# A change to a kernel

A Trainium2 kernel in Tile for eight cores. Each change is traced through the code before it is run; then its result is given, and at the end why.

## The inputs

From the reference program:

~~~python
kernel_name = 'mk_seq_postln_d1_jaxref_r4_92e410'
~~~

The reference program's inputs, by name, type and shape, before any split over the cores:

~~~text
L0_attn_inputs: bfloat16 [4, 2048, 256]
L0_attn_Wq: bfloat16 [256, 256]
L0_attn_bq: bfloat16 [256]
L0_attn_Wk: bfloat16 [256, 256]
L0_attn_bk: bfloat16 [256]
L0_attn_Wv: bfloat16 [256, 256]
L0_attn_bv: bfloat16 [256]
L0_attn_Wo: bfloat16 [256, 256]
L0_attn_bo: bfloat16 [256]
L0_ffn_w_gate: bfloat16 [704, 256]
L0_ffn_w_up: bfloat16 [704, 256]
L0_ffn_w_down: bfloat16 [256, 704]
~~~

## The kernel

This version passes the check below.

~~~python
import numpy as np
import ml_dtypes
import concourse.bass as bass
from concourse import mybir
from concourse.masks import make_identity
BF = mybir.dt.bfloat16
F32 = mybir.dt.float32
I32 = mybir.dt.int32
I16 = mybir.dt.int16
AF = mybir.ActivationFunctionType
OP = mybir.AluOpType
AX = mybir.AxisListType
D = 256
S = 2048
NH = 16
HD = 16
NF = 704
NKB = 16
QTOK = 1024
CHUNKS = [4, 2, 1, 1]
TIE = 1.0 + 2.0 ** -21
def input_shard_spec():
    return {"L0_attn_inputs": (("core_a", "core_b"), None, None)}
def _split3(v):
    hi = float(np.float32(ml_dtypes.bfloat16(v)))
    mid = float(np.float32(ml_dtypes.bfloat16(v - hi)))
    lo = float(np.float32(ml_dtypes.bfloat16(v - hi - mid)))
    return hi, mid, lo
def kernel(tc, ins, outs):
    nc = tc.nc
    x_d = ins["L0_attn_inputs"]
    out_d = outs[0]
    pid = nc.partition_id()
    half = pid % 2
    with tc.sbuf_pool(name="const", bufs=1) as cp, \
            tc.sbuf_pool(name="work", bufs=2) as wp, \
            tc.sbuf_pool(name="work1", bufs=1) as w1, \
            tc.sbuf_pool(name="pexp", bufs=5) as pp:
        ident = cp.tile([128, 128], BF, name="ident")
        make_identity(nc, ident[:])
        x_sb = cp.tile([128, 16, D], BF, name="x_sb")
        xr = x_d[0, :, :].rearrange("(t p) d -> p t d", p=128)
        w_raw = {nm: cp.tile([128, 2, D], BF, name="r" + nm) for nm in ("Wk", "Wq", "Wv", "Wo")}
        brow = cp.tile([1, 4, D], BF, name="brow")
        def ld_w(eng, nm):
            eng.dma_start(out=w_raw[nm][:], in_=ins["L0_attn_" + nm][:, :].rearrange("(k p) n -> p k n", p=128))
        def ld_x(eng, i):
            eng.dma_start(out=x_sb[:, 4 * i:4 * i + 4, :], in_=xr[:, 4 * i:4 * i + 4, :])
        ld_x(nc.sync, 0)
        ld_w(nc.scalar, "Wk")
        ld_x(nc.sync, 1)
        ld_w(nc.scalar, "Wq")
        ld_x(nc.sync, 2)
        ld_x(nc.scalar, 3)
        for i, nm in enumerate(("bq", "bk", "bv", "bo")):
            (nc.sync if i % 2 else nc.scalar).dma_start(out=brow[:, i, :], in_=ins["L0_attn_" + nm][:].rearrange("(o n) -> o n", o=1))
        ld_w(nc.sync, "Wv")
        ld_w(nc.sync, "Wo")
        xres = cp.tile([128, 8, D], BF, name="xres")
        nc.sync.dma_start(out=xres[:], in_=x_d[0, bass.ds(half * QTOK, QTOK), :].rearrange("(t p) d -> p t d", p=128))
        wg_raw = cp.tile([128, 6, D], BF, name="wg_raw")
        wu_raw = cp.tile([128, 6, D], BF, name="wu_raw")
        wd_raw = cp.tile([128, 2, NF], BF, name="wd_raw")
        for t, nm in ((wg_raw, "L0_ffn_w_gate"), (wu_raw, "L0_ffn_w_up")):
            nc.sync.dma_start(out=t[:, 0:5, :], in_=ins[nm][0:640, :].rearrange("(t p) d -> p t d", p=128))
            nc.sync.dma_start(out=t[0:64, 5, :], in_=ins[nm][640:704, :])
        nc.sync.dma_start(out=wd_raw[:], in_=ins["L0_ffn_w_down"][:, :].rearrange("(t p) d -> p t d", p=128))
        U32 = mybir.dt.uint32
        pos = cp.tile([128, S], BF, name="pos")
        biasK = cp.tile([128, NH, 32], BF, name="biasK")
        biasQ = cp.tile([128, NH, 32], BF, name="biasQ")
        wkp = cp.tile([128, 2, NH, 32], BF, name="wkp")
        wqp = cp.tile([128, 2, NH, 32], BF, name="wqp")
        bvz = cp.tile([128, 2, D], BF, name="bvz")
        ones1 = cp.tile([128, 128], BF, name="ones1")
        zer = cp.tile([128, 512], BF, name="zer")
        vA = cp.tile([128, NKB, NH, 17], BF, name="vA")
        two = cp.tile([1, 8], I32, name="two")
        nc.vector.memset(pos[:], 0.0)
        nc.vector.memset(wkp[:], 0.0)
        nc.vector.memset(pos[0:1, :].bitcast(U32), 0x3F803F80)
        nc.vector.memset(biasK[:], 0.0)
        nc.vector.memset(biasK[32:33, :, 16:19], 1.0)
        nc.vector.memset(biasK[64:65, :, 19:22], 1.0)
        nc.vector.memset(wqp[:], 0.0)
        nc.vector.memset(biasQ[:], 0.0)
        nc.gpsimd.iota(two[:], [[-1, 8]], base=127, channel_multiplier=0)
        nc.gpsimd.iota(pos[32:33, :], [[128, 16], [0, 128]], base=-1920, channel_multiplier=0,
                       allow_small_or_imprecise_dtypes=True)
        nc.gpsimd.iota(pos[64:65, :], [[0, 16], [1, 128]], base=-127, channel_multiplier=0,
                       allow_small_or_imprecise_dtypes=True)
        nc.gpsimd.memset(ones1[:], 0.0)
        nc.gpsimd.memset(ones1[0:1, :], 1.0)
        nc.gpsimd.memset(bvz[:], 0.0)
        nc.gpsimd.memset(zer[:], 0.0)
        nc.gpsimd.memset(vA[:, :, :, 16], 1.0)
        nc.vector.tensor_scalar(two[:], two[:], 23, None, OP.logical_shift_left)
        p2b = two[:].bitcast(F32).unsqueeze(2).to_broadcast([1, 8, 2])
        bq_v = biasQ[0:1].rearrange("p (m e) j -> p m e j", e=2)
        for j, c in enumerate(_split3(2.0 ** -0.5)):
            nc.vector.tensor_scalar(bq_v[:, :, 0, 16 + j:20 + j:3], p2b, c, None, OP.mult)
        nc.vector.tensor_scalar(bq_v[:, :, 1, 16:20:3], p2b, 0.5, None, OP.mult)
        hv = lambda ap: ap.rearrange("p (h d) -> p h d", d=HD)
        for k in range(2):
            nc.vector.tensor_copy(wkp[:, k, :, 0:16], hv(w_raw["Wk"][:, k, :]))
        for k in range(2):
            nc.vector.tensor_scalar(wqp[:, k, :, 0:16], hv(w_raw["Wq"][:, k, :]), 0.25, None, OP.mult)
        nc.vector.tensor_scalar(biasQ[0:1, :, 0:16], hv(brow[:, 0, :]), 0.25, None, OP.mult)
        nc.vector.tensor_copy(biasK[0:1, :, 0:16], hv(brow[:, 1, :]))
        nc.vector.tensor_copy(bvz[0:1, :, :], brow[:, 2:4, :])
        xT = cp.tile([128, 2, S], BF, name="xT")
        kT = cp.tile([128, 4, S], BF, name="kT")
        qT = cp.tile([128, 4, QTOK], BF, name="qT")
        def evac(i, out, in_):
            if i % 2 == 0:
                nc.vector.tensor_copy(out, in_)
            else:
                nc.scalar.copy(out, in_)
        ofs = nc.tensor.partition_id() % 2 * QTOK
        def k_unit(pool, Q, n, ei, tag):
            ps = pool.tile([128, 512], F32, name="kps", tag=tag)
            lw = wkp[:].rearrange("p k (q h) j -> p k q (h j)", q=4)
            lb = biasK[:].rearrange("p (q h) j -> p q (h j)", q=4)
            for k in range(2):
                nc.tensor.matmul(ps[:], lw[:, k, Q, :], xT[:, k, 512 * n:512 * n + 512], start=(k == 0), stop=False)
            nc.tensor.matmul(ps[:], lb[:, Q, :], pos[:, 512 * n:512 * n + 512], start=False, stop=True)
            evac(ei, kT[:, Q, 512 * n:512 * n + 512], ps[:])
        def q_unit(pool, Q, n, ei, tag):
            ps = pool.tile([128, 512], F32, name="qps", tag=tag)
            lw = wqp[:].rearrange("p k (q h) j -> p k q (h j)", q=4)
            lb = biasQ[:].rearrange("p (q h) j -> p q (h j)", q=4)
            for k in range(2):
                nc.tensor.matmul(ps[:], lw[:, k, Q, :], xT[:, k, bass.ds(ofs + 512 * n, 512)], start=(k == 0), stop=False)
            nc.tensor.matmul(ps[:], lb[:, Q, :], pos[:, 0:512], start=False, stop=True)
            evac(ei, qT[:, Q, 512 * n:512 * n + 512], ps[:])
        def v_unit(pool, n, ei, tag):
            ps = pool.tile([128, 2, D], F32, name="vps", tag=tag)
            for j in range(2):
                kb = 2 * n + j
                for k in range(2):
                    nc.tensor.matmul(ps[:, j, :], xT[:, k, 128 * kb:128 * kb + 128], w_raw["Wv"][:, k, :], start=(k == 0), stop=False)
                nc.tensor.matmul(ps[:, j, :], ones1[:], bvz[:, 0, :], start=False, stop=True)
            evac(ei, vA[:, 2 * n:2 * n + 2, :, 0:16], ps[:].rearrange("p t (h d) -> p t h d", d=HD))
        with tc.psum_pool(name="pro", bufs=8) as pro:
            for n in range(4):
                tp = pro.tile([128, 2, 512], BF, name="tp", tag="pro")
                for k in range(2):
                    for t in range(4):
                        nc.tensor.transpose(tp[:, k, 128 * t:128 * t + 128], x_sb[:, 4 * n + t, 128 * k:128 * k + 128], ident[:])
                evac(n, xT[:, :, 512 * n:512 * n + 512], tp[:])
                if n == 0:
                    k_unit(pro, 0, 0, 1, "pro")
            q_unit(pro, 0, 0, 0, "pro")
            k_unit(pro, 0, 1, 1, "pro")
        def quant(src, dst, F, exact, np_=128):
            G = F // 16
            dt, it = (F32, I32) if exact else (BF, I16)
            v3 = lambda ap: ap.rearrange("p (g e) -> p g e", e=16)
            am = wp.tile([128, 44], F32, name="am", tag="am")
            rc = wp.tile([128, 44], F32, name="rc", tag="rc")
            nc.vector.tensor_reduce(am[0:np_, 0:G], v3(src), AX.X, OP.max, apply_absolute_value=True)
            nc.vector.tensor_scalar(am[0:np_, 0:G], am[0:np_, 0:G], TIE / 6.0, TIE * 1e-12, OP.mult, OP.max)
            nc.vector.reciprocal(rc[0:np_, 0:G], am[0:np_, 0:G])
            bc = lambda t: t[0:np_, 0:G].unsqueeze(2).to_broadcast([np_, G, 16])
            sfx = "f" if exact else "b"
            xn = wp.tile([128, NF], dt, name="xn", tag="xn" + sfx)
            cc = wp.tile([128, NF], dt, name="cc", tag="cc" + sfx)
            xa, ca = xn[0:np_, 0:F], cc[0:np_, 0:F]
            nc.vector.tensor_tensor(v3(xa), v3(src), bc(rc), OP.mult)
            nc.vector.tensor_scalar(ca.bitcast(it), xa.bitcast(it), 0x7F800000 if exact else 0x7F80, None, OP.bitwise_and)
            nc.vector.tensor_scalar(ca, ca, 1.0, 1.5 * 2.0 ** 22 if exact else 96.0, OP.max, OP.mult)
            nc.vector.tensor_tensor(xa, xa, ca, OP.add)
            nc.vector.tensor_tensor(xa, xa, ca, OP.subtract)
            nc.vector.tensor_tensor(v3(dst), v3(xa), bc(am), OP.mult)
        wgT = cp.tile([128, 2, NF], BF, name="wgT")
        wuT = cp.tile([128, 2, NF], BF, name="wuT")
        wdT = cp.tile([128, 6, D], BF, name="wdT")
        l_all = cp.tile([128, 128], F32, name="l_all")
        res = cp.tile([128, 8, D], BF, name="res")
        out_v = out_d[:, :, :].rearrange("b s d -> (b s) d").rearrange("(r t p) d -> p r t d", p=128, t=8)
        with tc.psum_pool(name="sps", bufs=2, reuse_waits="tile") as sps, \
                tc.psum_pool(name="pvp", bufs=1, reuse_waits="tile") as pvp, \
                tc.psum_pool(name="mps", bufs=1, reuse_waits="tile") as mps:
            def weights():
                for raw, dst in ((wg_raw, wgT), (wu_raw, wuT)):
                    for t in range(6):
                        np_ = 128 if t < 5 else 64
                        qd = wp.tile([128, D], BF, name="wq8", tag="wq8")
                        quant(raw[0:np_, t, :], qd[0:np_, :], D, True, np_)
                        tp = mps.tile([128, 2, 128], BF, name="wtp", tag="m")
                        for k in range(2):
                            nc.tensor.transpose(tp[:, k, 0:np_], qd[0:np_, 128 * k:128 * k + 128], ident[0:np_, 0:np_])
                        nc.vector.tensor_copy(dst[:, :, 128 * t:128 * t + np_], tp[:, :, 0:np_])
                        yield
                for t in range(2):
                    qd = wp.tile([128, NF], BF, name="wq9", tag="wq9")
                    quant(wd_raw[:, t, :], qd[:], NF, True)
                    tp = mps.tile([128, 6, 128], BF, name="wtp2", tag="m")
                    for k in range(6):
                        c = 128 if k < 5 else 64
                        nc.tensor.transpose(tp[0:c, k, :], qd[:, 128 * k:128 * k + c], ident[:])
                    nc.vector.tensor_copy(wdT[:, 0:5, 128 * t:128 * t + 128], tp[:, 0:5, :])
                    nc.vector.tensor_copy(wdT[0:64, 5, 128 * t:128 * t + 128], tp[0:64, 5, :])
                    yield
            ctx_tiles = {}
            def attention(qt0, nq, bg):
                W = 128 * nq
                kpb = 512 // W
                ctx = cp.tile([128, nq, D], BF, name="ctx", tag=f"ctx{qt0}")
                ctx_tiles[qt0] = ctx
                banks = [(Q, jb, g) for Q in range(4) for jb in range(NKB // kpb) for g in range(4)]
                groups = [banks[i:i + 3] for i in range(0, len(banks), 3)]
                pend = []
                state = {}
                def pv_group(grp, P):
                    for s, (Q, jb, g) in enumerate(grp):
                        if Q not in state:
                            pv = pvp.tile([128, 4, nq, 17], F32, name="pv", tag="pv")
                            state[Q] = pv
                            nc.tensor.matmul(pv[:].rearrange("p a b c -> p (a b c)"), zer[:, 0:128], zer[:, 0:4 * nq * 17],
                                             start=True, stop=False, skip_group_check=True)
                        pv = state[Q]
                        for j in range(kpb):
                            kb = jb * kpb + j
                            for t in range(nq):
                                nc.tensor.matmul(pv[:, g, t, :], P[:, s, j * W + 128 * t:j * W + 128 * t + 128],
                                                 vA[:, kb, 4 * Q + g, :], start=False, stop=(kb == NKB - 1), skip_group_check=True)
                        if jb == NKB // kpb - 1 and g == 3:
                            ls = l_all[:, 16 * qt0 + Q * 4 * nq:16 * qt0 + (Q + 1) * 4 * nq]
                            ls3 = ls.rearrange("p (g t) -> p g t", g=4)
                            nc.vector.tensor_copy(ls3, pv[:, :, :, 16])
                            rl = wp.tile([128, 16], F32, name="rl", tag="rl")
                            nc.vector.reciprocal(rl[:, 0:4 * nq], ls)
                            r4 = rl[:, 0:4 * nq].rearrange("p (g t) -> p g t", g=4)
                            for t in range(nq):
                                nc.vector.tensor_tensor(
                                    ctx[:, t, 64 * Q:64 * Q + 64].rearrange("p (g d) -> p g d", d=16),
                                    pv[:, :, t, 0:16], r4[:, :, t].unsqueeze(2).to_broadcast([128, 4, 16]), OP.mult)
                for gi, grp in enumerate(groups):
                    sp = sps.tile([128, 3, 512], F32, name="sp", tag="s")
                    for s, (Q, jb, g) in enumerate(grp):
                        for j in range(kpb):
                            kb = jb * kpb + j
                            nc.tensor.matmul(sp[:, s, j * W:(j + 1) * W], kT[32 * g:32 * g + 32, Q, 128 * kb:128 * kb + 128],
                                             qT[32 * g:32 * g + 32, Q, 128 * qt0:128 * qt0 + W], start=True, stop=True)
                    P = pp.tile([128, 3, 512], BF, name="P", tag="P")
                    n = len(grp)
                    nc.scalar.activation(P[:, 0:n, :], sp[:, 0:n, :], AF.Exp)
                    pend.append((grp, P))
                    if len(pend) > 2:
                        pv_group(*pend.pop(0))
                    bg(gi)
                for a in pend:
                    pv_group(*a)
            def rsqrt(var, out, n):
                a = wp.tile([128, 4], F32, name="nwa", tag="nwa")
                b = wp.tile([128, 4], F32, name="nwb", tag="nwb")
                a, b = a[:, 0:n], b[:, 0:n]
                nc.vector.tensor_scalar(a, var, 1e-5, None, OP.add)
                nc.vector.tensor_scalar(b.bitcast(I32), a.bitcast(I32), 1, None, OP.logical_shift_right)
                nc.vector.tensor_scalar(out.bitcast(I32), b.bitcast(I32), -1.0, float(0x5F3759DF), OP.mult, OP.add)
                for _ in range(3):
                    nc.vector.tensor_tensor(b, out, out, OP.mult)
                    nc.vector.scalar_tensor_tensor(b, b, -0.5, a, OP.mult, OP.mult)
                    nc.vector.scalar_tensor_tensor(out, b, 1.5, out, OP.add, OP.mult)
            def layernorm(src, dst, n):
                mv = wp.tile([128, 4, 2], F32, name="mv", tag="mv")
                for t in range(n):
                    st = wp.tile([128, 6], F32, name="st", tag="st")
                    nc.vector.bn_stats(st[:], src[t])
                    nc.vector.bn_aggr(mv[:, t, :], st[:])
                rs = wp.tile([128, 4], F32, name="rs", tag="rs")
                rsqrt(mv[:, 0:n, 1], rs[:, 0:n], n)
                for t in range(n):
                    nc.vector.tensor_scalar(dst[t], src[t], mv[:, t, 0:1], rs[:, t:t + 1], OP.subtract, OP.mult)
            def post(qt0, nq):
                ctx = ctx_tiles[qt0]
                xs = w1.tile([128, 4, D], F32, name="xs", tag="xs")
                x1 = w1.tile([128, 4, D], F32, name="x1", tag="x1")
                for t in range(nq):
                    tp = mps.tile([128, 2, 128], BF, name="ctp", tag="m")
                    for k in range(2):
                        nc.tensor.transpose(tp[:, k, :], ctx[:, t, 128 * k:128 * k + 128], ident[:])
                    cT = wp.tile([128, 2, 128], BF, name="cT", tag="cT")
                    nc.vector.tensor_copy(cT[:], tp[:])
                    ps = mps.tile([128, D], F32, name="ops", tag="m")
                    for k in range(2):
                        nc.tensor.matmul(ps[:], cT[:, k, :], w_raw["Wo"][:, k, :], start=(k == 0), stop=False)
                    nc.tensor.matmul(ps[:], ones1[:], bvz[:, 1, :], start=False, stop=True)
                    nc.vector.tensor_tensor(xs[:, t, :], ps[:], xres[:, qt0 + t, :], OP.add)
                    yield
                layernorm([xs[:, t, :] for t in range(nq)], [x1[:, t, :] for t in range(nq)], nq)
                yield
                ys = w1.tile([128, 4, D], F32, name="ys", tag="ys")
                for t in range(nq):
                    xq = wp.tile([128, D], BF, name="xq", tag="xq")
                    quant(x1[:, t, :], xq[:], D, False)
                    tp = mps.tile([128, 2, 128], BF, name="xtp", tag="m")
                    for k in range(2):
                        nc.tensor.transpose(tp[:, k, :], xq[:, 128 * k:128 * k + 128], ident[:])
                    xqT = wp.tile([128, 2, 128], BF, name="xqT", tag="xqT")
                    nc.vector.tensor_copy(xqT[:], tp[:])
                    yield
                    hh = wp.tile([128, NF], BF, name="hh", tag="hh")
                    for c in range(2):
                        cs = slice(352 * c, 352 * c + 352)
                        gp = mps.tile([128, 352], F32, name="gp", tag="m")
                        for k in range(2):
                            nc.tensor.matmul(gp[:], xqT[:, k, :], wgT[:, k, cs], start=(k == 0), stop=(k == 1))
                        th = wp.tile([128, 352], F32, name="th", tag="th")
                        nc.scalar.activation(th[:], gp[:], AF.Tanh, scale=0.5)
                        sg = wp.tile([128, 352], F32, name="sg", tag="sg")
                        nc.vector.scalar_tensor_tensor(sg[:], th[:], 1.0, gp[:], OP.add, OP.mult)
                        up = mps.tile([128, 352], F32, name="up", tag="m")
                        for k in range(2):
                            nc.tensor.matmul(up[:], xqT[:, k, :], wuT[:, k, cs], start=(k == 0), stop=(k == 1))
                        nc.vector.scalar_tensor_tensor(hh[:, cs], sg[:], 0.5, up[:], OP.mult, OP.mult)
                        yield
                    hq = wp.tile([128, NF], BF, name="hq", tag="hq")
                    quant(hh[:], hq[:], NF, False)
                    yield
                    tp = mps.tile([128, 6, 128], BF, name="htp", tag="m")
                    for k in range(6):
                        c = 128 if k < 5 else 64
                        nc.tensor.transpose(tp[0:c, k, :], hq[:, 128 * k:128 * k + c], ident[:])
                    hT = wp.tile([128, 6, 128], BF, name="hT", tag="hT")
                    nc.vector.tensor_copy(hT[:, 0:5, :], tp[:, 0:5, :])
                    nc.vector.tensor_copy(hT[0:64, 5, :], tp[0:64, 5, :])
                    yield
                    ps = mps.tile([128, D], F32, name="dps", tag="m")
                    for k in range(6):
                        c = 128 if k < 5 else 64
                        nc.tensor.matmul(ps[:], hT[0:c, k, :], wdT[0:c, k, :], start=(k == 0), stop=(k == 5))
                    nc.vector.tensor_tensor(ys[:, t, :], ps[:], x1[:, t, :], OP.add)
                    yield
                layernorm([ys[:, t, :] for t in range(nq)], [res[:, qt0 + t, :] for t in range(nq)], nq)
            def send(qt0, nq):
                ev = cp.tile([128, 8, nq * D], BF, name="ev", tag=f"ev{qt0}")
                mine = res[:, qt0:qt0 + nq, :].rearrange("p t d -> p (t d)")
                with tc.collective(replica_groups=[list(range(8))], shared_outs=[ev[:]], sems=1) as cc:
                    (recv,) = cc.sems
                    inc = cc.remote_dma_broadcast_einops(ev[:], mine, remote_sem=recv, repeat="R p f -> S p R f")
                    cc.wait_inc(recv, inc, acquire=[ev[:]])
                for t in range(nq):
                    nc.sync.dma_start(out=out_v[:, :, qt0 + t, :], in_=ev[:, :, t * D:(t + 1) * D])
            def first_bg():
                at = {}
                add = lambda g, f: at.setdefault(g, []).append(f)
                for n in range(8):
                    add(int(2.6 * n), lambda n=n: v_unit(mps, n, 0, "m"))
                add(3, lambda: k_unit(mps, 0, 2, 0, "m"))
                add(8, lambda: k_unit(mps, 0, 3, 0, "m"))
                for Q in range(1, 4):
                    g0 = 21 * Q - 12
                    add(g0, lambda Q=Q: q_unit(mps, Q, 0, 0, "m"))
                    for n in range(4):
                        add(g0 + 2 + 2 * n, lambda Q=Q, n=n: k_unit(mps, Q, n, 0, "m"))
                for Q in range(4):
                    add(62 + 2 * Q, lambda Q=Q: q_unit(mps, Q, 1, 0, "m"))
                wgen = weights()
                def bg(gi):
                    for f in at.get(gi, []):
                        f()
                    if gi >= 22 and gi % 3 == 0:
                        next(wgen, None)
                return bg, wgen
            def post_bg(qt0, nq, ngroups):
                gen = post(qt0, nq)
                total = 2 * nq + 1 + 8 * nq
                def bg(gi):
                    if gi < 3:
                        return
                    want = (gi - 2) * total / (ngroups * 0.8)
                    while bg.done < want and not bg.end:
                        try:
                            next(gen)
                            bg.done += 1
                        except StopIteration:
                            bg.end = True
                            send(qt0, nq)
                bg.done = 0
                bg.end = False
                return bg
            q0 = 0
            prev = None
            for ci, nq in enumerate(CHUNKS):
                if ci == 0:
                    bg, wgen = first_bg()
                else:
                    bg = post_bg(*prev, 64 * nq // 3)
                attention(q0, nq, bg)
                if ci == 0:
                    for _ in wgen:
                        pass
                elif not bg.end:
                    bg(10 ** 6)
                prev = (q0, nq)
                q0 += nq
            for _ in post(*prev):
                pass
            send(*prev)
~~~

## The check

Each version is built for the chip and then run in the instruction-level simulator with its race detector on. The run must end, and the outputs must be finite and agree with the reference within bounds. A version can fail by a data race, a semaphore race, a deadlock, NaN or inf, wrong values, a read of memory that it has not written, or a refusal by the build. The simulator fills memory that was never written with NaN and refuses most reads of bytes that still belong to an earlier tile. Tile gives a tile its slot at its first write; tiles of one tag take their slots in the order in which the code first writes them, while other ready work may be reordered; a deadlock over slots is found when the kernel is built.

## Change 1, to the kernel above

~~~diff
--- before.py
+++ after.py
@@ -35,7 +35,7 @@
     with tc.sbuf_pool(name="const", bufs=1) as cp, \
             tc.sbuf_pool(name="work", bufs=2) as wp, \
             tc.sbuf_pool(name="work1", bufs=1) as w1, \
-            tc.sbuf_pool(name="pexp", bufs=5) as pp:
+            tc.sbuf_pool(name="pexp", bufs=6) as pp:
         ident = cp.tile([128, 128], BF, name="ident")
         make_identity(nc, ident[:])
         x_sb = cp.tile([128, 16, D], BF, name="x_sb")
@@ -74,7 +74,7 @@
         bvz = cp.tile([128, 2, D], BF, name="bvz")
         ones1 = cp.tile([128, 128], BF, name="ones1")
         zer = cp.tile([128, 512], BF, name="zer")
-        vA = cp.tile([128, NKB, NH, 17], BF, name="vA")
+        vA = cp.tile([128, NKB, NH, 32], BF, name="vA")
         two = cp.tile([1, 8], I32, name="two")
         nc.vector.memset(pos[:], 0.0)
         nc.vector.memset(wkp[:], 0.0)
@@ -93,6 +93,7 @@
         nc.gpsimd.memset(ones1[0:1, :], 1.0)
         nc.gpsimd.memset(bvz[:], 0.0)
         nc.gpsimd.memset(zer[:], 0.0)
+        nc.gpsimd.memset(vA[:, :, :, 16:32], 0.0)
         nc.gpsimd.memset(vA[:, :, :, 16], 1.0)
         nc.vector.tensor_scalar(two[:], two[:], 23, None, OP.logical_shift_left)
         p2b = two[:].bitcast(F32).unsqueeze(2).to_broadcast([1, 8, 2])
@@ -178,66 +179,139 @@
         l_all = cp.tile([128, 128], F32, name="l_all")
         res = cp.tile([128, 8, D], BF, name="res")
         out_v = out_d[:, :, :].rearrange("b s d -> (b s) d").rearrange("(r t p) d -> p r t d", p=128, t=8)
-        with tc.psum_pool(name="sps", bufs=2, reuse_waits="tile") as sps, \
+        STEP = 1120.0
+        class Sched:
+            def __init__(self):
+                self.now = 0
+                self.dve = 0.0
+                self.free = [0, 0]
+                self.threads = []
+            def cost(self, ns):
+                self.dve = max(self.dve, self.now * STEP + 300) + ns
+            def done_in(self):
+                return max(1, int(np.ceil((self.dve + 200 - self.now * STEP) / STEP)))
+            def spawn(self, gen, front=False):
+                th = [self.now, 0, 0, gen, None]
+                if front:
+                    self.threads.insert(0, th)
+                else:
+                    self.threads.append(th)
+            def step(self):
+                for th in list(self.threads):
+                    while th[0] <= self.now:
+                        got = [i for i in range(2) if self.free[i] <= self.now][:th[1]]
+                        if len(got) < th[1]:
+                            break
+                        for i in got:
+                            self.free[i] = self.now + th[2]
+                        try:
+                            nxt = th[3].send([f"m{i}" for i in got] if th[4] else None)
+                            th[4] = True
+                            th[0], th[1], th[2] = self.now + nxt[0], nxt[1], nxt[2]
+                        except StopIteration:
+                            self.threads.remove(th)
+                            break
+                self.now += 1
+        sc = Sched()
+        with tc.psum_pool(name="sps", bufs=1, reuse_waits="tile") as sps, \
                 tc.psum_pool(name="pvp", bufs=1, reuse_waits="tile") as pvp, \
-                tc.psum_pool(name="mps", bufs=1, reuse_waits="tile") as mps:
+                tc.psum_pool(name="mps", bufs=1, reuse_waits="tile") as mps, \
+                tc.manual_schedule(engines={mybir.EngineType.PE, mybir.EngineType.Activation}):
+            def proj():
+                items = []
+                for n in range(8):
+                    items.append((3 * n - 3, lambda tg, n=n: v_unit(mps, n, 0, tg)))
+                items.append((5, lambda tg: k_unit(mps, 0, 2, 0, tg)))
+                items.append((11, lambda tg: k_unit(mps, 0, 3, 0, tg)))
+                for Q in range(1, 4):
+                    g0 = 25 * Q - 9
+                    items.append((g0, lambda tg, Q=Q: q_unit(mps, Q, 0, 0, tg)))
+                    for n in range(4):
+                        items.append((g0 + 1 + 5 * n, lambda tg, Q=Q, n=n: k_unit(mps, Q, n, 0, tg)))
+                for Q in range(4):
+                    items.append((80 + 2 * Q, lambda tg, Q=Q: q_unit(mps, Q, 1, 0, tg)))
+                items.sort(key=lambda a: a[0])
+                for g, f in items:
+                    (tg,) = yield (max(0, g - sc.now), 1, 1)
+                    f(tg)
+                    sc.cost(620)
             def weights():
+                yield (16, 0, 0)
                 for raw, dst in ((wg_raw, wgT), (wu_raw, wuT)):
                     for t in range(6):
                         np_ = 128 if t < 5 else 64
                         qd = wp.tile([128, D], BF, name="wq8", tag="wq8")
                         quant(raw[0:np_, t, :], qd[0:np_, :], D, True, np_)
-                        tp = mps.tile([128, 2, 128], BF, name="wtp", tag="m")
+                        sc.cost(2000)
+                        (tg,) = yield (sc.done_in(), 1, 1)
+                        tp = mps.tile([128, 2, 128], BF, name="wtp", tag=tg)
                         for k in range(2):
                             nc.tensor.transpose(tp[:, k, 0:np_], qd[0:np_, 128 * k:128 * k + 128], ident[0:np_, 0:np_])
                         nc.vector.tensor_copy(dst[:, :, 128 * t:128 * t + np_], tp[:, :, 0:np_])
-                        yield
+                        sc.cost(250)
+                        yield (2, 0, 0)
                 for t in range(2):
                     qd = wp.tile([128, NF], BF, name="wq9", tag="wq9")
                     quant(wd_raw[:, t, :], qd[:], NF, True)
-                    tp = mps.tile([128, 6, 128], BF, name="wtp2", tag="m")
+                    sc.cost(5000)
+                    (tg,) = yield (sc.done_in(), 1, 1)
+                    tp = mps.tile([128, 6, 128], BF, name="wtp2", tag=tg)
                     for k in range(6):
                         c = 128 if k < 5 else 64
                         nc.tensor.transpose(tp[0:c, k, :], qd[:, 128 * k:128 * k + c], ident[:])
                     nc.vector.tensor_copy(wdT[:, 0:5, 128 * t:128 * t + 128], tp[:, 0:5, :])
                     nc.vector.tensor_copy(wdT[0:64, 5, 128 * t:128 * t + 128], tp[0:64, 5, :])
-                    yield
+                    sc.cost(600)
+                    yield (2, 0, 0)
             ctx_tiles = {}
-            def attention(qt0, nq, bg):
+            fin = {}
+            def finalize(qt0, nq, Q, cu):
+                ctx = ctx_tiles[qt0]
+                (tg,) = yield (sc.done_in(), 1, 1)
+                tp = mps.tile([128, nq, 4, 32], BF, name="ftp", tag=tg)
+                for t in range(nq):
+                    nc.tensor.transpose(tp[:, t].rearrange("p g d -> p (g d)"), cu[:, 128 * t:128 * t + 128], ident[:])
+                ls = l_all[:, 16 * qt0 + Q * 4 * nq:16 * qt0 + (Q + 1) * 4 * nq].rearrange("p (t g) -> p t g", g=4)
+                nc.vector.tensor_copy(ls, tp[:, :, :, 16])
+                rl = wp.tile([128, 4, 4], F32, name="rl", tag="rl")
+                nc.vector.reciprocal(rl[:, 0:nq], ls)
+                nc.vector.tensor_tensor(ctx[:, :, 64 * Q:64 * Q + 64].rearrange("p t (g d) -> p t g d", d=16),
+                                        tp[:, :, :, 0:16], rl[:, 0:nq].unsqueeze(3).to_broadcast([128, nq, 4, 16]), OP.mult)
+                sc.cost(250 + 75 * nq)
+                fin[qt0] += 1
+            def attention(qt0, nq):
                 W = 128 * nq
                 kpb = 512 // W
-                ctx = cp.tile([128, nq, D], BF, name="ctx", tag=f"ctx{qt0}")
-                ctx_tiles[qt0] = ctx
+                ctx_tiles[qt0] = cp.tile([128, nq, D], BF, name="ctx", tag=f"ctx{qt0}")
+                fin[qt0] = 0
                 banks = [(Q, jb, g) for Q in range(4) for jb in range(NKB // kpb) for g in range(4)]
-                groups = [banks[i:i + 3] for i in range(0, len(banks), 3)]
+                groups = []
+                i = 0
+                while i < len(banks):
+                    n = 3 if len(groups) % 2 == 0 else 2
+                    groups.append(banks[i:i + n])
+                    i += n
                 pend = []
-                state = {}
-                def pv_group(grp, P):
-                    for s, (Q, jb, g) in enumerate(grp):
-                        if Q not in state:
-                            pv = pvp.tile([128, 4, nq, 17], F32, name="pv", tag="pv")
-                            state[Q] = pv
-                            nc.tensor.matmul(pv[:].rearrange("p a b c -> p (a b c)"), zer[:, 0:128], zer[:, 0:4 * nq * 17],
-                                             start=True, stop=False, skip_group_check=True)
-                        pv = state[Q]
-                        for j in range(kpb):
-                            kb = jb * kpb + j
-                            for t in range(nq):
-                                nc.tensor.matmul(pv[:, g, t, :], P[:, s, j * W + 128 * t:j * W + 128 * t + 128],
-                                                 vA[:, kb, 4 * Q + g, :], start=False, stop=(kb == NKB - 1), skip_group_check=True)
-                        if jb == NKB // kpb - 1 and g == 3:
-                            ls = l_all[:, 16 * qt0 + Q * 4 * nq:16 * qt0 + (Q + 1) * 4 * nq]
-                            ls3 = ls.rearrange("p (g t) -> p g t", g=4)
-                            nc.vector.tensor_copy(ls3, pv[:, :, :, 16])
-                            rl = wp.tile([128, 16], F32, name="rl", tag="rl")
-                            nc.vector.reciprocal(rl[:, 0:4 * nq], ls)
-                            r4 = rl[:, 0:4 * nq].rearrange("p (g t) -> p g t", g=4)
-                            for t in range(nq):
-                                nc.vector.tensor_tensor(
-                                    ctx[:, t, 64 * Q:64 * Q + 64].rearrange("p (g d) -> p g d", d=16),
-                                    pv[:, :, t, 0:16], r4[:, :, t].unsqueeze(2).to_broadcast([128, 4, 16]), OP.mult)
+                cur = {}
+                def pv_bank(bank, P, s):
+                    Q, jb, g = bank
+                    if Q not in cur:
+                        cur[Q] = pvp.tile([128, W], F32, name="pv", tag="pv")
+                    pv = cur[Q]
+                    for j in range(kpb):
+                        kb = jb * kpb + j
+                        nc.tensor.matmul(pv[32 * g:32 * g + 32, :], vA[:, kb, 4 * Q + g, :], P[:, s, j * W:(j + 1) * W],
+                                         start=(kb == 0), stop=(kb == NKB - 1), skip_group_check=True)
+                    if jb == NKB // kpb - 1 and g == 3:
+                        cu = wp.tile([128, 512], BF, name="cu", tag="cu")
+                        nc.vector.tensor_copy(cu[:, 0:W], pv[:])
+                        sc.cost(W * 1.05 + 60)
+                        sc.spawn(finalize(qt0, nq, Q, cu), front=True)
+                        return True
+                    return False
                 for gi, grp in enumerate(groups):
-                    sp = sps.tile([128, 3, 512], F32, name="sp", tag="s")
+                    sz = 3 if gi % 2 == 0 else 2
+                    sp = sps.tile([128, sz, 512], F32, name="sp", tag=f"s{sz}")
                     for s, (Q, jb, g) in enumerate(grp):
                         for j in range(kpb):
                             kb = jb * kpb + j
@@ -246,12 +320,14 @@
                     P = pp.tile([128, 3, 512], BF, name="P", tag="P")
                     n = len(grp)
                     nc.scalar.activation(P[:, 0:n, :], sp[:, 0:n, :], AF.Exp)
-                    pend.append((grp, P))
-                    if len(pend) > 2:
-                        pv_group(*pend.pop(0))
-                    bg(gi)
+                    sc.step()
+                    if gi % 2 == 1 or gi == len(groups) - 1:
+                        stop = False
+                        while pend and not stop:
+                            stop = pv_bank(*pend.pop(0))
+                    pend += [(b, P, s) for s, b in enumerate(grp)]
                 for a in pend:
-                    pv_group(*a)
+                    pv_bank(*a)
             def rsqrt(var, out, n):
                 a = wp.tile([128, 4], F32, name="nwa", tag="nwa")
                 b = wp.tile([128, 4], F32, name="nwb", tag="nwb")
@@ -263,77 +339,106 @@
                     nc.vector.tensor_tensor(b, out, out, OP.mult)
                     nc.vector.scalar_tensor_tensor(b, b, -0.5, a, OP.mult, OP.mult)
                     nc.vector.scalar_tensor_tensor(out, b, 1.5, out, OP.add, OP.mult)
-            def layernorm(src, dst, n):
-                mv = wp.tile([128, 4, 2], F32, name="mv", tag="mv")
-                for t in range(n):
-                    st = wp.tile([128, 6], F32, name="st", tag="st")
-                    nc.vector.bn_stats(st[:], src[t])
-                    nc.vector.bn_aggr(mv[:, t, :], st[:])
+            def ln_stats(mv, t, src):
+                st = wp.tile([128, 6], F32, name="st", tag="st")
+                nc.vector.bn_stats(st[:], src)
+                nc.vector.bn_aggr(mv[:, t, :], st[:])
+            def ln_apply(mv, src, dst, n):
                 rs = wp.tile([128, 4], F32, name="rs", tag="rs")
                 rsqrt(mv[:, 0:n, 1], rs[:, 0:n], n)
                 for t in range(n):
                     nc.vector.tensor_scalar(dst[t], src[t], mv[:, t, 0:1], rs[:, t:t + 1], OP.subtract, OP.mult)
-            def post(qt0, nq):
+            def ffn(t, x1, ys, mv2, state):
+                while state["active"] >= 2 or state["next"] != t:
+                    yield (1, 0, 0)
+                state["active"] += 1
+                state["next"] += 1
+                xq = wp.tile([128, D], BF, name="xq", tag="xq")
+                quant(x1[:, t, :], xq[:], D, False)
+                sc.cost(2000)
+                (tg,) = yield (sc.done_in(), 1, 1)
+                tp = mps.tile([128, 2, 128], BF, name="xtp", tag=tg)
+                for k in range(2):
+                    nc.tensor.transpose(tp[:, k, :], xq[:, 128 * k:128 * k + 128], ident[:])
+                xqT = wp.tile([128, 2, 128], BF, name="xqT", tag="xqT")
+                nc.vector.tensor_copy(xqT[:], tp[:])
+                sc.cost(250)
+                hh = wp.tile([128, NF], BF, name="hh", tag="hh")
+                for c in range(2):
+                    ta, tb = yield (sc.done_in(), 2, 3)
+                    cs = slice(352 * c, 352 * c + 352)
+                    gp = mps.tile([128, 352], F32, name="gp", tag=ta)
+                    up = mps.tile([128, 352], F32, name="up", tag=tb)
+                    for k in range(2):
+                        nc.tensor.matmul(gp[:], xqT[:, k, :], wgT[:, k, cs], start=(k == 0), stop=(k == 1))
+                    for k in range(2):
+                        nc.tensor.matmul(up[:], xqT[:, k, :], wuT[:, k, cs], start=(k == 0), stop=(k == 1))
+                    th = wp.tile([128, 352], F32, name="th", tag="th")
+                    nc.scalar.activation(th[:], gp[:], AF.Tanh, scale=0.5)
+                    yield (1, 0, 0)
+                    sg = wp.tile([128, 352], F32, name="sg", tag="sg")
+                    nc.vector.scalar_tensor_tensor(sg[:], th[:], 1.0, gp[:], OP.add, OP.mult)
+                    nc.vector.scalar_tensor_tensor(hh[:, cs], sg[:], 0.5, up[:], OP.mult, OP.mult)
+                    sc.cost(900)
+                hq = wp.tile([128, NF], BF, name="hq", tag="hq")
+                quant(hh[:], hq[:], NF, False)
+                sc.cost(4300)
+                (tg,) = yield (sc.done_in(), 1, 1)
+                tp = mps.tile([128, 6, 128], BF, name="htp", tag=tg)
+                for k in range(6):
+                    c = 128 if k < 5 else 64
+                    nc.tensor.transpose(tp[0:c, k, :], hq[:, 128 * k:128 * k + c], ident[:])
+                hT = wp.tile([128, 6, 128], BF, name="hT", tag="hT")
+                nc.vector.tensor_copy(hT[:, 0:5, :], tp[:, 0:5, :])
+                nc.vector.tensor_copy(hT[0:64, 5, :], tp[0:64, 5, :])
+                sc.cost(600)
+                (tg,) = yield (sc.done_in(), 1, 1)
+                ps = mps.tile([128, D], F32, name="dps", tag=tg)
+                for k in range(6):
+                    c = 128 if k < 5 else 64
+                    nc.tensor.matmul(ps[:], hT[0:c, k, :], wdT[0:c, k, :], start=(k == 0), stop=(k == 5))
+                nc.vector.tensor_tensor(ys[:, t, :], ps[:], x1[:, t, :], OP.add)
+                ln_stats(mv2, t, ys[:, t, :])
+                sc.cost(800)
+                state["active"] -= 1
+                state["done"] += 1
+            lock = {"x": 0}
+            def post(qt0, nq, order):
+                while fin[qt0] < 4 or lock["x"] != order:
+                    yield (1, 0, 0)
                 ctx = ctx_tiles[qt0]
                 xs = w1.tile([128, 4, D], F32, name="xs", tag="xs")
                 x1 = w1.tile([128, 4, D], F32, name="x1", tag="x1")
+                mv = wp.tile([128, 4, 2], F32, name="mv", tag="mv")
                 for t in range(nq):
-                    tp = mps.tile([128, 2, 128], BF, name="ctp", tag="m")
+                    (tg,) = yield (sc.done_in(), 1, 1)
+                    tp = mps.tile([128, 2, 128], BF, name="ctp", tag=tg)
                     for k in range(2):
                         nc.tensor.transpose(tp[:, k, :], ctx[:, t, 128 * k:128 * k + 128], ident[:])
                     cT = wp.tile([128, 2, 128], BF, name="cT", tag="cT")
                     nc.vector.tensor_copy(cT[:], tp[:])
-                    ps = mps.tile([128, D], F32, name="ops", tag="m")
+                    sc.cost(250)
+                    (tg,) = yield (sc.done_in(), 1, 1)
+                    ps = mps.tile([128, D], F32, name="ops", tag=tg)
                     for k in range(2):
                         nc.tensor.matmul(ps[:], cT[:, k, :], w_raw["Wo"][:, k, :], start=(k == 0), stop=False)
                     nc.tensor.matmul(ps[:], ones1[:], bvz[:, 1, :], start=False, stop=True)
                     nc.vector.tensor_tensor(xs[:, t, :], ps[:], xres[:, qt0 + t, :], OP.add)
-                    yield
-                layernorm([xs[:, t, :] for t in range(nq)], [x1[:, t, :] for t in range(nq)], nq)
-                yield
+                    ln_stats(mv, t, xs[:, t, :])
+                    sc.cost(800)
+                ln_apply(mv, [xs[:, t, :] for t in range(nq)], [x1[:, t, :] for t in range(nq)], nq)
+                sc.cost(1000 + 200 * nq)
                 ys = w1.tile([128, 4, D], F32, name="ys", tag="ys")
+                mv2 = wp.tile([128, 4, 2], F32, name="mv2", tag="mv2")
+                state = {"active": 0, "next": 0, "done": 0}
                 for t in range(nq):
-                    xq = wp.tile([128, D], BF, name="xq", tag="xq")
-                    quant(x1[:, t, :], xq[:], D, False)
-                    tp = mps.tile([128, 2, 128], BF, name="xtp", tag="m")
-                    for k in range(2):
-                        nc.tensor.transpose(tp[:, k, :], xq[:, 128 * k:128 * k + 128], ident[:])
-                    xqT = wp.tile([128, 2, 128], BF, name="xqT", tag="xqT")
-                    nc.vector.tensor_copy(xqT[:], tp[:])
-                    yield
-                    hh = wp.tile([128, NF], BF, name="hh", tag="hh")
-                    for c in range(2):
-                        cs = slice(352 * c, 352 * c + 352)
-                        gp = mps.tile([128, 352], F32, name="gp", tag="m")
-                        for k in range(2):
-                            nc.tensor.matmul(gp[:], xqT[:, k, :], wgT[:, k, cs], start=(k == 0), stop=(k == 1))
-                        th = wp.tile([128, 352], F32, name="th", tag="th")
-                        nc.scalar.activation(th[:], gp[:], AF.Tanh, scale=0.5)
-                        sg = wp.tile([128, 352], F32, name="sg", tag="sg")
-                        nc.vector.scalar_tensor_tensor(sg[:], th[:], 1.0, gp[:], OP.add, OP.mult)
-                        up = mps.tile([128, 352], F32, name="up", tag="m")
-                        for k in range(2):
-                            nc.tensor.matmul(up[:], xqT[:, k, :], wuT[:, k, cs], start=(k == 0), stop=(k == 1))
-                        nc.vector.scalar_tensor_tensor(hh[:, cs], sg[:], 0.5, up[:], OP.mult, OP.mult)
-                        yield
-                    hq = wp.tile([128, NF], BF, name="hq", tag="hq")
-                    quant(hh[:], hq[:], NF, False)
-                    yield
-                    tp = mps.tile([128, 6, 128], BF, name="htp", tag="m")
-                    for k in range(6):
-                        c = 128 if k < 5 else 64
-                        nc.tensor.transpose(tp[0:c, k, :], hq[:, 128 * k:128 * k + c], ident[:])
-                    hT = wp.tile([128, 6, 128], BF, name="hT", tag="hT")
-                    nc.vector.tensor_copy(hT[:, 0:5, :], tp[:, 0:5, :])
-                    nc.vector.tensor_copy(hT[0:64, 5, :], tp[0:64, 5, :])
-                    yield
-                    ps = mps.tile([128, D], F32, name="dps", tag="m")
-                    for k in range(6):
-                        c = 128 if k < 5 else 64
-                        nc.tensor.matmul(ps[:], hT[0:c, k, :], wdT[0:c, k, :], start=(k == 0), stop=(k == 5))
-                    nc.vector.tensor_tensor(ys[:, t, :], ps[:], x1[:, t, :], OP.add)
-                    yield
-                layernorm([ys[:, t, :] for t in range(nq)], [res[:, qt0 + t, :] for t in range(nq)], nq)
+                    sc.spawn(ffn(t, x1, ys, mv2, state))
+                while state["done"] < nq:
+                    yield (1, 0, 0)
+                ln_apply(mv2, [ys[:, t, :] for t in range(nq)], [res[:, qt0 + t, :] for t in range(nq)], nq)
+                sc.cost(1000 + 200 * nq)
+                lock["x"] += 1
+                send(qt0, nq)
             def send(qt0, nq):
                 ev = cp.tile([128, 8, nq * D], BF, name="ev", tag=f"ev{qt0}")
                 mine = res[:, qt0:qt0 + nq, :].rearrange("p t d -> p (t d)")
@@ -343,59 +448,12 @@
                     cc.wait_inc(recv, inc, acquire=[ev[:]])
                 for t in range(nq):
                     nc.sync.dma_start(out=out_v[:, :, qt0 + t, :], in_=ev[:, :, t * D:(t + 1) * D])
-            def first_bg():
-                at = {}
-                add = lambda g, f: at.setdefault(g, []).append(f)
-                for n in range(8):
-                    add(int(2.6 * n), lambda n=n: v_unit(mps, n, 0, "m"))
-                add(3, lambda: k_unit(mps, 0, 2, 0, "m"))
-                add(8, lambda: k_unit(mps, 0, 3, 0, "m"))
-                for Q in range(1, 4):
-                    g0 = 21 * Q - 12
-                    add(g0, lambda Q=Q: q_unit(mps, Q, 0, 0, "m"))
-                    for n in range(4):
-                        add(g0 + 2 + 2 * n, lambda Q=Q, n=n: k_unit(mps, Q, n, 0, "m"))
-                for Q in range(4):
-                    add(62 + 2 * Q, lambda Q=Q: q_unit(mps, Q, 1, 0, "m"))
-                wgen = weights()
-                def bg(gi):
-                    for f in at.get(gi, []):
-                        f()
-                    if gi >= 22 and gi % 3 == 0:
-                        next(wgen, None)
-                return bg, wgen
-            def post_bg(qt0, nq, ngroups):
-                gen = post(qt0, nq)
-                total = 2 * nq + 1 + 8 * nq
-                def bg(gi):
-                    if gi < 3:
-                        return
-                    want = (gi - 2) * total / (ngroups * 0.8)
-                    while bg.done < want and not bg.end:
-                        try:
-                            next(gen)
-                            bg.done += 1
-                        except StopIteration:
-                            bg.end = True
-                            send(qt0, nq)
-                bg.done = 0
-                bg.end = False
-                return bg
+            sc.spawn(proj())
+            sc.spawn(weights())
             q0 = 0
-            prev = None
             for ci, nq in enumerate(CHUNKS):
-                if ci == 0:
-                    bg, wgen = first_bg()
-                else:
-                    bg = post_bg(*prev, 64 * nq // 3)
-                attention(q0, nq, bg)
-                if ci == 0:
-                    for _ in wgen:
-                        pass
-                elif not bg.end:
-                    bg(10 ** 6)
-                prev = (q0, nq)
+                attention(q0, nq)
+                sc.spawn(post(q0, nq, ci))
                 q0 += nq
-            for _ in post(*prev):
-                pass
-            send(*prev)
+            while sc.threads:
+                sc.step()
~~~

### Trace

**1. Hunks in order.**
- `pexp` goes from 5 to 6 slots of P.
- `vA` widens from 17 to 32 columns per head. A GpSimd memset of columns 16:32 to 0 is added ahead of the memset of column 16 to 1.
- `Sched` is added: Python-time threads, a DVE cost estimate, two PSUM tags `m0`/`m1`.
- `sps` becomes bufs=1 with tags `s3`/`s2`. `manual_schedule` covers PE and Activation.
- `proj`, `weights`, `post` and the new `ffn` and `finalize` become generators that yield (delay, slots, hold).
- PV is turned round: `vA` is stationary, P moving, out `pv[32g:32g+32, :]`. New tiles are `cu`, `ftp` and `mv2`.
- The tail loop becomes `while sc.threads: sc.step()`.

**2. PSUM space.** `s3` is 3 banks, `s2` 2, `pv` [128,512] F32 1, `m0` and `m1` 1 each: 8 banks. The largest m tile is `vps`, 2×256×4 = 2048 B. `pro` closes first. It fits exactly.

**3. SBUF space, bytes per partition, rounded to 32.**
- Const: ident 256, x_sb 8192, w_raw 4096, brow 2048, xres 4096, wg/wu raw 6144, wd 2816, pos 4096, biases 2048, wkp/wqp 4096, bvz 1024, ones1 256, zer 1024, vA 16384, two 32, xT 8192, kT 16384, qT 8192, wgT/wuT 5632, wdT 3072, l_all 512, res 4096, ctx 4096, ev 32768. Sum 139552.
- Work, one slot: am/rc 384, xnf/ccf 5632, xnb/ccb 2816, wq8 512, wq9 1408, rl 64, cu 1024, six small tags 192, cT/xq/xqT 1536, hh/hq 2816, th/sg 2816, hT 1536. Sum 20736, twice 41472.
- work1 12288; pexp 6×3072 = 18432.
- Total 211744. The Trainium skill's SBUF page gives about 208 KiB usable, 212992. The margin is about 1,200 B: it fits on the printed tiles, and small hidden constants would still fit.

**4. Is all of the stationary operand written?** `vA[:, kb, 4Q+g, :]` reads 32 columns. Columns 0:16 come from `v_unit`, 17:32 from the zero memset, 16 from the ones memset, which follows the zero one in the code and overlaps it, so it is ordered after it. No column is missing.

**5. Does `v_unit` precede each PV read?** At step 0 `proj` is primed, takes m0 for v0, then m1 for v1 (g=0). Then v2 comes at 3, k(0,2) at 5, v3 at 6, v4 at 9, k(0,3) at 11, v7 at 18. Odd gi = 2m+1 drains banks through 5m+2, after `sc.step()`. Bank 16 (v2) drains at gi 7, bank 32 (v4) at 13, bank 56 (v7) at 23. Each comes later than its writer.

**6. kT and qT before the scores.** Group 2m starts at bank 5m. Bank 32 (kb 8) is in group 12, k(0,2) at 5; bank 48 is in group 19, k(0,3) at 11. For Q=1, bank 64 is in group 25 against 16 and 17; bank 112 in group 44 against 32. For Q=3, bank 192 is in group 76 against 66 and 67; bank 240 in group 96 against 82. `q_unit(Q,1)` at 80..86 precedes chunk 1, which starts at step 103. Slot contention costs a few steps, within these gaps.

**7. PV accumulation.** `start=(kb == 0)` on [32, W] clears bits over the bank for quadrant g only; the PSUM page of the Trainium skill says groups in different quadrants of one bank are independent. With W=256, j=0,1 give kb=2jb+j, so start falls once per g and stop at kb 15. K is 128 throughout, so there is no second row tile in the bank; output starts 0/32/64/96 are legal column tiles. All 128 partitions are written before `cu[:, 0:W]` copies `pv`.

**8. `finalize` layout.** `cu` row 32g+d transposes to column 32g+d of `ftp`, so `tp[:, t, g, 16]` is the row sum and 0:16 the context. The output is BF in even aligned runs. The multiply has one PSUM input and three free dims. `ls` as (t g) matches `rl[:, 0:nq]`. Sum and numerator are now rounded to bf16, about 2^-9 relative each, where `ctx` was already bf16. That is a small loss of accuracy, though the check's bounds are not printed.

**9. m slots.** Hold 1 users emit the matmuls and the reader in one resume. `gp`/`up` are held 3 steps; their last readers are emitted after `yield (1, 0, 0)`, at now+1. Every accessor therefore precedes the next first write of that tag. `ta, tb` receives two names, since `got` must have length 2.

**10. P slots.** Before an odd drain, groups gi-2, gi-1 and gi are live. After a `stop`, leftovers from up to two groups stay, then gi, gi+1, gi+2: at most 5, against 6.

**11. Can `cu` deadlock?** PE runs in code order, so a third `cu` emitted ahead of the first one's transposes, with the next `pv` matmul ahead of them too, could block `pv` for ever. Tightest is W=128: Q ends at banks 15, 31, 47, 63, drained at gi 7, 13, 19 and the end (26). Two Qs are 12 steps apart. The `finalize` spawned at gi 7 first runs at step 8 and stays ahead of the third `cu` if it emits by step 19, that is if delay plus slot wait is ≤ 11. Backlog: one `ffn` burst is 900+4300 = 5200 ns; a second `ffn` must wait 3 steps (3360 ns) for both slots, so about 1840+5200 plus a few hundred, near 7.5 µs, `done_in` 7 or 8. Slot wait is at most 2 or 3, with `front=True`. About 10 to 11: tight, but that needs the worst alignment; earlier chunks have 25 or more steps.

**12. Other two-slot tags.** `state["active"] >= 2` keeps two `ffn` alive, so xq, xqT, hh, hq, hT, th and sg have at most two live. `lock["x"]` serialises posts, so the single slots xs, x1, ys and `mv`, `mv2` are safe.

**13. Weights before use.** Twelve tiles at about 5 steps from 16 reach 76, two at 7 reach 90, some slip. The first `ffn` matmul follows step 103, `fin` = 4, four two-stage context tiles and a layernorm. wgT, wuT and wdT are written.

**14. Termination and hidden parts.** `ffn` threads spawned in a step run next step; each wait polls, and `done`, `lock` and `fin` are all incremented. `send` is unchanged, ordered by `lock`. The body of `manual_schedule` is not shown; nothing printed conflicts with it, since PE and ACT code order is consistent with every dependency traced.

**15. Weighing.** No certain fault was found. The remaining risks are the SBUF margin of about 1,200 B, the `cu` distance and the bf16 rounding. The riskiest new access is the third `cu` write, closed by `sc.spawn(finalize(qt0, nq, Q, cu), front=True)` and the 12-step spacing. The forecast is a pass.

Verdict before the run: it passes the check (chance of passing: 77 in 100).

### Result

The version passed the check.

## Why change 1 passed

A near version read memory that it had not written, or went out of bounds:

~~~text
concourse.bass_interp.WorkerFailure: Worker process crashed during simulation: 1 (exit code 1), 2 (exit code 1), 3 (exit code 1), 4 (exit code 1), 5 (exit code 1), 6 (exit code 1), 7 (exit code 1), 8 (exit code 1)
Worker 1 raised RuntimeError: Attempt to read data for sbuf tensor vA_154 (id: 25) accessed memory that's partially uninitialized
(The other workers' errors are in this exception's `raised`, and on stderr.)
~~~

From that version to this one (the hunks that bear on the fault; one other is left out):

~~~diff
--- before.py
+++ after.py
@@ -199,18 +199,17 @@
             def step(self):
                 for th in list(self.threads):
-                    wake, nb, hold, gen, started = th
-                    if wake > self.now:
-                        continue
-                    got = [i for i in range(2) if self.free[i] <= self.now][:nb]
-                    if len(got) < nb:
-                        continue
-                    for i in got:
-                        self.free[i] = self.now + hold
-                    try:
-                        nxt = gen.send([f"m{i}" for i in got] if started else None)
-                        th[4] = True
-                        th[0], th[1], th[2] = self.now + nxt[0], nxt[1], nxt[2]
-                    except StopIteration:
-                        self.threads.remove(th)
+                    while th[0] <= self.now:
+                        got = [i for i in range(2) if self.free[i] <= self.now][:th[1]]
+                        if len(got) < th[1]:
+                            break
+                        for i in got:
+                            self.free[i] = self.now + th[2]
+                        try:
+                            nxt = th[3].send([f"m{i}" for i in got] if th[4] else None)
+                            th[4] = True
+                            th[0], th[1], th[2] = self.now + nxt[0], nxt[1], nxt[2]
+                        except StopIteration:
+                            self.threads.remove(th)
+                            break
                 self.now += 1
         sc = Sched()
@@ -234,5 +233,5 @@
                 items.sort(key=lambda a: a[0])
                 for g, f in items:
-                    (tg,) = yield (max(1, g - sc.now), 1, 1)
+                    (tg,) = yield (max(0, g - sc.now), 1, 1)
                     f(tg)
                     sc.cost(620)
@@ -322,4 +321,5 @@
                     n = len(grp)
                     nc.scalar.activation(P[:, 0:n, :], sp[:, 0:n, :], AF.Exp)
+                    sc.step()
                     if gi % 2 == 1 or gi == len(groups) - 1:
                         stop = False
@@ -327,5 +327,4 @@
                             stop = pv_bank(*pend.pop(0))
                     pend += [(b, P, s) for s, b in enumerate(grp)]
-                    sc.step()
                 for a in pend:
                     pv_bank(*a)
~~~

The easiest place to break is the first PV matmul on `vA`. The rule comes from the code and the message: a write orders a read only if the code emits it first, and PV reads all 32 columns.

For chunk 0, `kpb` is 1. The first drain is at gi 1 and starts with bank 0, which reads `vA[:, 0, 0, :]`. Columns 16:32 come from the memsets; columns 0:16 come only from `v_unit(0)`.

Near version: step 0 only primes `proj`, which yields `max(1, g - sc.now)`, so `v_unit(0)` is due at step 1. That step stood after the drain of gi 1, so the PV matmul was emitted first. The message names `vA_154` as "partially uninitialized", which fits written 16:32 beside unwritten 0:16. It does not name the read; in code order bank 0's, at gi 1, is the first, and only banks 0 to 2 drain ahead of their writer.

Here `max(0, g - sc.now)` and `while th[0] <= self.now` let `proj` be primed and emit `v_unit(0)` within step 0. `sc.step()` also stands before the drain, so step 1 precedes it too. By the code either half alone puts this writer first; neither half was run alone.

Later writers also precede their drains: v4 at step 9 against bank 32 at gi 13.

On a chip. No chip run of this version is shown, and a pass in the simulator leaves that open.

The trace in hindsight. The forecast was right. Step 5 decided it: it placed v0 in step 0, noted that the drain follows `sc.step()`, and its formula puts banks 0 to 2 at gi 1. Step 4 closed the columns.

Step 11 is false in "earlier chunks have 25 or more steps". In chunk 1, Q1's `cu` comes at gi 27 and the third after gi 50: 23 steps. Q2's comes at gi 39 and the third at gi 7 of chunk 2: 19. Q3's comes at the end and the third at gi 13: 14. The 12 steps called tightest still are.

The result settles the open doubts for the check: the margin of about 1,200 B, the `cu` distance and the bf16 rounding. Step 11's backlog was an estimate, and step 14 left the unseen `manual_schedule` open. Step 15 ranked `cu` as riskiest, not `vA`.

To carry over. When a hand-made scheduler emits producers and consumers in one loop, trace the first trip: count which step emits the first producer and whether that step stands before the first consumer in code order.
